# A change to a kernel

A Trainium2 kernel in Tile. Each change is traced through the code before it is run; then its result is given, and at the end why.

## The inputs

From the reference program:

~~~python
kernel_name = 'mk_xattn_ffn_d2_seqx_r8_87b434'
~~~

The reference program's inputs, by name, type and shape:

~~~text
x: float32 [32, 64, 512]
ctx_4096: float32 [32, 64, 512]
L0_xattn_Wq: float32 [512, 4096]
L0_xattn_bq: float32 [4096]
L0_xattn_Wkv: float32 [512, 2048]
L0_xattn_bkv: float32 [2048]
L0_xattn_Wo: float32 [4096, 512]
L0_xattn_bo: float32 [512]
L0_ffn_gate_w: float32 [512, 8]
L0_ffn_up_w: float32 [512, 1024]
L0_ffn_down_w: float32 [1024, 512]
L0_ffn_fc1_w: float32 [512, 256]
L0_ffn_fc2_w: float32 [256, 512]
L0_ffn_expert_w: float32 [256, 256]
L0_ffn_ln_gamma: float32 [512]
L0_ffn_ln_beta: float32 [512]
L1_xattn_wq: float32 [512, 512]
L1_xattn_wk: float32 [128, 512]
L1_xattn_wv: float32 [128, 512]
L1_xattn_wo: float32 [512, 512]
L1_xattn_ln_w: float32 [512]
L1_ffn_W_gate: float32 [512, 8]
L1_ffn_b_gate: float32 [8]
L1_ffn_W_e: float32 [8, 512, 512]
L1_ffn_b_e: float32 [8, 512]
~~~

## The kernel

This version passes the check below. Parts that the changes do not touch are left out, as marked.

~~~python
import math
from contextlib import ExitStack
import concourse.bass as bass
import concourse.tile as tile
from concourse import mybir
from concourse.masks import make_identity
from concourse._compat import with_exitstack
F32 = mybir.dt.float32
I32 = mybir.dt.int32
AF = mybir.ActivationFunctionType
ALU = mybir.AluOpType
AX = mybir.AxisListType
PSUM = bass.MemoryType.PSUM
P = 128
T = 2048
HID = 512
KT = HID // P
CH = 512
NC = T // CH
TT = CH // P
NG = 8
NE = 8
EPS = 1e-5
@with_exitstack
def layers(ctx: ExitStack, tc: tile.TileContext, a: dict, out: bass.AP):
    nc = tc.nc
    const = ctx.enter_context(tc.tile_pool(name="const", bufs=1))
    xpool = ctx.enter_context(tc.tile_pool(name="xres", bufs=1))
    work = ctx.enter_context(tc.tile_pool(name="work", bufs=2))
    small = ctx.enter_context(tc.tile_pool(name="small", bufs=4))
    psum = ctx.enter_context(tc.tile_pool(name="psum", bufs=2, space=PSUM))
    dram = ctx.enter_context(tc.tile_pool(name="dram", bufs=1, space=bass.MemoryType.DRAM))
    arena = xpool.tile([P, NE, KT, HID], F32, tag="arena", name="arena")
    def t8(name):
        return work.tile([P, 4, 512], F32, tag="t8", name=name, bufs=4)
    def t4(name):
        return work.tile([P, 2, 512], F32, tag="t4", name=name, bufs=3)
    def t2(name):
        return work.tile([P, 512], F32, tag="t2", name=name, bufs=7)
    def ps_mm(name):
        return psum.tile([P, 512], F32, tag="mm", name=name, bufs=4)
    def ps_sc(name):
        return psum.tile([P, 512], F32, tag="sc", name=name, bufs=2)
    def ps_tr(name):
        return psum.tile([P, 512], F32, tag="tr", name=name, bufs=2)
# ... lines 46 to 54 stand in the diff
    def rows(ap):
        return ap.rearrange("(k p) n -> p k n", p=P)
    def part(w, at, k, n):
        return w[:, at : at + k * n].rearrange("p (k n) -> p k n", k=k)
    def load_attn0(g):
        w = weights[:, g % 2]
        wq, wk = part(w, 0, KT, 512), part(w, 2048, KT, P)
        wv, wo = part(w, 2560, KT, P), part(w, 3072, 4, HID)
        nc.sync.dma_start(wk, rows(a["Wkv"][:, g * P : (g + 1) * P]))
        nc.sync.dma_start(wq, rows(a["Wq"][:, g * 512 : (g + 1) * 512]))
        nc.sync.dma_start(wv, rows(a["Wkv"][:, (NG + g) * P : (NG + g + 1) * P]))
        nc.sync.dma_start(wo, rows(a["Wo"][g * 512 : (g + 1) * 512, :]))
        return wq, wk, wv, wo
    def load_up():
        w = weights[:, 0]
        up, latent = part(w, 0, KT, 1024), part(w, 4096, KT, 256)
        nc.sync.dma_start(up, rows(a["up_w"]))
        return up, latent
    def fold_latent(dst):
        fc1 = t4("fc1").rearrange("p a (b n) -> p (a b) n", n=256)
        nc.sync.dma_start(fc1, rows(a["fc1_w"]))
        fc1T = t4("fc1T")
        for l in range(2):
            pt = ps_tr(f"pt_fc1_{l}")
# ... lines 79 to 84 left out
        nc.sync.dma_start(expert_w, rows(a["expert_w"]))
        for m in range(KT):
# ... lines 87 to 91 left out
            nc.scalar.copy(dst[:, m, :], pf[:, 0:256])
    def load_down():
        w = weights[:, 1]
        down, fc2 = part(w, 0, 8, HID), part(w, 4096, 2, HID)
        nc.sync.dma_start(down, rows(a["down_w"]))
        nc.sync.dma_start(fc2, rows(a["fc2_w"]))
        return down, fc2
    def load_attn1():
# ... lines 100 to 105 left out
        nc.sync.dma_start(wk, rows(a["wk1"]))
        nc.sync.dma_start(wv, rows(a["wv1"]))
        nc.sync.dma_start(wq, rows(a["wq1"]))
        nc.sync.dma_start(wo, rows(a["wo1"]))
        return wq, wk, wv, wo, kT, vb
    def load_experts():
        for e in range(NE):
            nc.sync.dma_start(arena[:, e], rows(a["W_e"][e]))
    xs, ctxT = [], []
    for c in range(NC):
        for t in range(TT):
# ... lines 117 to 119 left out
            xs.append(x)
        if c == 0:
            w_next = load_attn0(0)
        ct = arena[:, NC + c]
        nc.sync.dma_start(ct, rows(a["ctxT"][:, c * CH : (c + 1) * CH]))
        ctxT.append(ct)
# ... lines 126 to 133 left out
    bo = constant("bo", [P, HID], a["bo"].broadcast_to([P, HID]))
    gate0 = constant("gate0", [P, KT, NE], rows(a["gate_w"]))
    ln_w = constant("ln_w", [P, KT], a["ln_wT"])
    gate1 = constant("gate1", [P, KT, NE], rows(a["W_gate"]))
    b_gate = constant("b_gate", [P, NE], a["b_gate"].broadcast_to([P, NE]))
    head_mask = const.tile([P, NG], F32, tag="head_mask", name="head_mask")
    nc.gpsimd.memset(head_mask, 1.0)
    nc.gpsimd.affine_select(
        out=head_mask, in_=head_mask, compare_op=ALU.is_ge, fill=0.0,
        base=0, pattern=[[-16, NG]], channel_multiplier=1,
    )
    nc.gpsimd.affine_select(
        out=head_mask, in_=head_mask, compare_op=ALU.is_ge, fill=0.0,
        base=15, pattern=[[16, NG]], channel_multiplier=-1,
    )
    half_mask = const.tile([P, 2], F32, tag="half_mask", name="half_mask")
    nc.gpsimd.memset(half_mask, 0.0)
    nc.gpsimd.memset(half_mask[0:64, 0:1], 1.0)
    nc.gpsimd.memset(half_mask[64:128, 1:2], 1.0)
    earlier = const.tile([P, NE, NE], F32, tag="earlier", name="earlier")
    nc.gpsimd.memset(earlier, 1.0)
    nc.gpsimd.affine_select(
        out=earlier, in_=earlier, compare_op=ALU.is_gt, fill=0.0,
        base=0, pattern=[[1, NE], [-1, NE]], channel_multiplier=0,
    )
    before = const.tile([P, P], F32, tag="before", name="before")
    nc.gpsimd.memset(before, 1.0)
    nc.gpsimd.affine_select(
        out=before, in_=before, compare_op=ALU.is_gt, fill=0.0,
        base=0, pattern=[[1, P]], channel_multiplier=-1,
    )
    ones = const.tile([P, P], F32, tag="ones", name="ones")
    nc.gpsimd.memset(ones, 1.0)
    steps = const.tile([P, 64], F32, tag="steps", name="steps")
    nc.gpsimd.iota(
        steps, pattern=[[1, 64]], base=0, channel_multiplier=0,
        allow_small_or_imprecise_dtypes=True,
    )
    GROUPS = [range(0, NC - 1), range(NC - 1, NC)]
    CAP = [len(cs) * CH for cs in GROUPS]
    NB = [2 * cap // P + NE - 1 for cap in CAP]
    xg = [dram.tile([NE * cap, HID], F32, name=f"xg{i}") for i, cap in enumerate(CAP)]
    yg = [dram.tile([nb * P, HID], F32, name=f"yg{i}") for i, nb in enumerate(NB)]
    start_row = const.tile([P, 2, NE], F32, tag="start_row", name="start_row")
    for i, cap in enumerate(CAP):
        nc.gpsimd.iota(
            start_row[:, i, :], pattern=[[cap, NE]], base=0, channel_multiplier=0,
            allow_small_or_imprecise_dtypes=True,
        )
    zero = const.tile([P, P], F32, tag="zero", name="zero")
    nc.gpsimd.memset(zero, 0.0)
    def clear_lists(e):
        for i, cap in enumerate(CAP):
            nc.sync.dma_start(
                xg[i][e * cap : (e + 1) * cap, :].rearrange("(p m) (k n) -> p (m k) n", p=P, n=P),
# ... lines 189 to 198 stand in the diff
        nc.vector.tensor_scalar(u, u, -0.5, 1.5, ALU.mult, ALU.add)
        nc.vector.tensor_tensor(y, y, u, ALU.mult)
        return y
    def row_stats(tiles, name):
        mv = small.tile([P, TT, 2], F32, tag="mv", name=f"mv_{name}")
        for t, x in enumerate(tiles):
            st = small.tile([P, 6], F32, tag="bnst", name=f"st_{name}_{t}")
            nc.vector.bn_stats(st, x)
            nc.vector.bn_aggr(mv[:, t, :], st)
        v = small.tile([P, TT], F32, tag="var", name=f"v_{name}")
        nc.vector.tensor_scalar(v, mv[:, :, 1], EPS, None, ALU.add)
        return mv, inv_sqrt(v, name)
    def normalized_T(c, name, res=None):
        tiles = xs[c * TT : (c + 1) * TT]
        mv, rstd = row_stats(tiles, name)
        if res is None:
            res = t8(f"fT_{name}")
        for t, x in enumerate(tiles):
            h = t2(f"h_{name}_{t}")
            nc.vector.tensor_scalar(
                h, x, mv[:, t, 0:1], rstd[:, t : t + 1], ALU.subtract, ALU.mult
            )
            pt = ps_tr(f"pt_{name}_{t}").rearrange("p (k n) -> p k n", k=KT)
            for k in range(KT):
# ... lines 223 to 229 stand in the diff
        nc.vector.tensor_reduce(mx, p3, AX.X, ALU.max)
        nc.vector.tensor_tensor(d3, p3, mx[:, :, None].broadcast_to([P, 8, 64]), ALU.subtract)
        nc.scalar.activation(dst, dst, AF.Exp, scale=scale)
        sm = small.tile([P, 8], F32, tag="sm", name=f"sm_{name}")
# ... lines 234 to 240 stand in the diff
    def q_pair(qT, p, b):
        return qT.rearrange("p a (b n) -> p (a b) n", n=P)[:, p * 8 + b, :]
    def add_to_x(i, ps):
        nc.vector.tensor_tensor(xs[i], ps, xs[i], ALU.add)
    hT = []
    def attn0_in(c):
        hT.append(normalized_T(c, f"a{c}", res=arena[:, c]))
        for t in range(TT):
            x = xs[c * TT + t]
            nc.gpsimd.tensor_tensor(x, x, bo, ALU.add)
    def attn0_keys(g, c, w):
        n = f"a{g}_{c}"
        pk = ps_mm(f"pk_{n}")
        accumulate_next(pk, [(w[1][:, k, :], ctxT[c][:, k, :]) for k in range(KT)])
        kT = t2(f"kT_{n}")
        nc.scalar.activation(kT, pk, AF.Identity, bias=bkv[:, g : g + 1])
        return kT
    def attn0_queries(g, c, w):
        n = f"a{g}_{c}"
        qT = t8(f"qT_{n}")
        for h in range(4):
            pq = ps_mm(f"pq_{n}_{h}")
            accumulate_next(
                pq, [(w[0][:, k, h * P : (h + 1) * P], hT[c][:, k, :]) for k in range(KT)]
            )
            nc.scalar.activation(
                q_heads(qT, h), pq.rearrange("p (b q) -> p b q", q=64),
                AF.Identity, bias=bq[:, 4 * g + h : 4 * g + h + 1],
            )
        return qT
    def attn0_values(g, c, w):
        n = f"a{g}_{c}"
        pv = ps_mm(f"pv_{n}")
        for t in range(TT):
            s = slice(t * P, (t + 1) * P)
            accumulate_next(pv[:, s], [(ctxT[c][:, k, s], w[2][:, k, :]) for k in range(KT)])
        v = t2(f"v_{n}")
        nc.vector.tensor_copy(v, pv)
        return v
    def attn0_scores(g, c, kT, qT):
        n = f"a{g}_{c}"
        at = t4(f"at_{n}")
        for p in range(2):
            sc = ps_sc(f"sc_{n}_{p}")
            for b in range(8):
                s = slice(b * 64, (b + 1) * 64)
                accumulate_next(sc[:, s], [(q_pair(qT, p, b), kT[:, s])])
            softmax(at[:, p, :], sc, 1.0 / math.sqrt(128), f"{n}_{p}")
        return at
    def attn0_turn(g, c, at):
        n = f"o{g}_{c}"
        atT = work.tile([P, TT, 2, P], F32, tag="t4", name=f"atT_{n}", bufs=3)
# ... lines 293 to 299 stand in the diff
        return atT
    def attn0_mix(g, c, v, atT):
        n = f"o{g}_{c}"
        oT = t8(f"oT_{n}")
        o5 = oT.rearrange("p h (t r q) -> p h t r q", t=TT, r=2)
        for u in range(2):
            po = [ps_mm(f"po_{n}_{u}_{r}") for r in range(2)]
            for i in range(2):
                t = 2 * u + i
                for r in range(2):
                    rr = slice(64 * r, 64 * r + 64)
                    accumulate_next(
                        po[r][:, i * 256 : (i + 1) * 256],
                        [(v[rr, t * P : (t + 1) * P], atT[rr, t, :, :])],
                    )
            for r in range(2):
                p4 = po[r].rearrange("p (t h q) -> p t h q", t=2, h=4)
                for i in range(2):
                    nc.vector.tensor_scalar(
                        o5[:, :, 2 * u + i, r, :], p4[:, i, :, :],
                        bkv[:, NG + g : NG + g + 1], None, ALU.add,
                    )
        return oT
    def attn0_out(g, c, w, oT):
        for t in range(TT):
            pp = ps_mm(f"pp_o{g}_{c}_{t}")
            accumulate_next(
# ... lines 327 to 330 left out
    last = None
    for i in range(NG * NC + 1):
        if i < NG * NC:
            g, c = divmod(i, NC)
            if c == 0:
                w = w_next
        if last is not None:
            gl, cl, wl, vl, atl = last
            atT = attn0_turn(gl, cl, atl)
        if i < NG * NC:
            kT = attn0_keys(g, c, w)
        if last is not None:
            oT = attn0_mix(gl, cl, vl, atT)
        if i < NG * NC:
            qT = attn0_queries(g, c, w)
            if g == 0 and c + 1 < NC:
                attn0_in(c + 1)
            v = attn0_values(g, c, w)
            at = attn0_scores(g, c, kT, qT)
        else:
            gamma, beta = arena[:, 0, 1, :], arena[:, 0, 2, :]
            nc.sync.dma_start(gamma, a["gamma"].broadcast_to([P, HID]))
            nc.sync.dma_start(beta, a["beta"].broadcast_to([P, HID]))
            up, latent = load_up()
            fold_latent(latent)
        if last is not None:
            attn0_out(gl, cl, wl, oT)
        if i < NG * NC:
            last = (g, c, w, v, at)
            if c == 0 and g + 1 < NG:
# ... lines 361 to 364 left out
    def ffn_in(c):
        n = f"f{c}"
        fT = normalized_T(c, n)
        lg = ps_tr(f"lg_{n}")
        for t in range(TT):
            accumulate(
                lg[:, t * NE : (t + 1) * NE],
                [(fT[:, k, t * P : (t + 1) * P], gate0[:, k, :]) for k in range(KT)],
            )
        logits = small.tile([P, TT, NE], F32, tag="lg", name=f"lgs_{n}")
        nc.vector.tensor_copy(
            logits, lg[:, : TT * NE].rearrange("p (t e) -> p t e", t=TT)
        )
        top = small.tile([P, TT, NE], F32, tag="top", name=f"top_{n}")
        for t in range(TT):
            nc.vector.max(top[:, t, :], logits[:, t, :])
        rw = small.tile([P, TT], F32, tag="rw", name=f"rw_{n}")
        nc.vector.tensor_tensor(rw, top[:, :, 0], top[:, :, 1], ALU.add)
        return fT, rw
    def ffn_up(c, fT):
        n = f"f{c}"
        hs = [t8(f"hs_{n}_{i}") for i in range(2)]
        for i in range(8):
# ... lines 388 to 393 left out
            nc.gpsimd.tensor_tensor(hs[i // 4][:, i % 4, :], r, r, ALU.mult)
# ... lines 395 to 402 left out
    def ffn_down(c, rw, hs, eo):
        n = f"f{c}"
        s8 = t8(f"s_{n}")
        for t in range(TT):
            s = slice(t * P, (t + 1) * P)
            pr = ps_sc(f"pr_{n}_{t}")
            accumulate(pr, [(eo[:, l, s], fc2[:, l, :]) for l in range(2)])
            rt = t2(f"rt_{n}_{t}")
            nc.scalar.activation(rt, pr, AF.Copy, scale=rw[:, t : t + 1])
            pd = ps_mm(f"pd_{n}_{t}")
            accumulate(pd, [(hs[i // 4][:, i % 4, s], down[:, i, :]) for i in range(8)])
            nc.vector.tensor_tensor(s8[:, t, :], pd, rt, ALU.add)
        mv, rstd = row_stats([s8[:, t, :] for t in range(TT)], f"{n}o")
        for t in range(TT):
            y = s8[:, t, :]
            nc.vector.tensor_scalar(
                y, y, mv[:, t, 0:1], rstd[:, t : t + 1], ALU.subtract, ALU.mult
            )
            nc.gpsimd.tensor_tensor(y, y, gamma, ALU.mult)
            nc.gpsimd.tensor_tensor(y, y, beta, ALU.add)
            x = xs[c * TT + t]
            nc.gpsimd.tensor_tensor(x, x, y, ALU.add)
    ready = ffn_in(0)
    for c in range(NC):
        fT, rw = ready
# ... lines 428 to 433 stand in the diff
        n = f"k{c}"
        pk = ps_mm(f"pk_{n}")
        accumulate_next(pk, [(wk1[:, k, :], ctxT[c][:, k, :]) for k in range(KT)])
        nc.scalar.copy(kT1[c], pk)
        for u in range(2):
            pv = ps_mm(f"pv_{n}_{u}")
            for i in range(4):
                b = 4 * u + i
                for r in range(2):
                    accumulate_next(
                        pv[64 * r : 64 * r + 64, i * P : (i + 1) * P],
                        [
                            (ctxT[c][:, k, b * 64 : (b + 1) * 64], wv1[:, k, :])
                            for k in range(KT)
# ... lines 448 to 497 stand in the diff
        atT = t4(f"atT_{n}").rearrange("p a (b n) -> p (a b) n", n=P)
        atT = atT.rearrange("p (i r) n -> p i r n", r=2)
# ... lines 500 to 506 stand in the diff
        return atT
# ... lines 508 to 514 stand in the diff
                    atT[:, i, :, :],
                    start=True,
                    stop=True,
                    tile_position=(0, 32 * i),
                )
            )
        nc.scalar.copy(
            oT[:, :, (b % 2) * 64 : (b % 2) * 64 + 64],
            po[:, :256].rearrange("p (j q) -> p j q", j=4),
        )
    def attn1_out(c, t, oT):
        pp = ps_mm(f"pp_{c}_{t}")
        accumulate_next(pp, [(oT[:, j, :], wo1[:, j, :]) for j in range(4)])
        add_to_x(c * TT + t, pp)
    def attn1_queries(c, rT, qT, heads):
        for j in heads:
            pq = ps_mm(f"pq_b{c}_{j}")
            accumulate_next(
                pq, [(wq1[:, k, j * P : (j + 1) * P], rT[:, k, :]) for k in range(KT)]
            )
            nc.scalar.copy(q_heads(qT, j), pq.rearrange("p (b q) -> p b q", q=64))
    counts, slots = {}, {}
    def route_logits(c, fT):
        n = f"e{c}"
        lg = ps_tr(f"lg_{n}")
        for t in range(TT):
            accumulate_next(
                lg[:, t * NE : (t + 1) * NE],
# ... lines 543 to 567 stand in the diff
        i = 0 if c in GROUPS[0] else 1
        cnt = ps_tr(f"cnt_{n}")
        k2 = keep.rearrange("p t e -> p (t e)")
# ... lines 571 to 587 stand in the diff
        i = 0 if c in GROUPS[0] else 1
        for t in tiles:
            for r in range(2):
                nc.gpsimd.indirect_dma_start(
                    out=xg[i],
                    out_offset=bass.IndirectOffsetOnAxis(ap=at[:, r, t : t + 1], axis=0),
                    in_=h[:, t, :],
                    in_offset=None,
# ... lines 596 to 654 stand in the diff
            v = nc.values_load(
                bi[0:1, 1, j : j + 1], engines=[mybir.EngineType.SP],
                min_val=0, max_val=NE * CAP[i] - P,
                skip_runtime_bounds_check_because="an expert's list and a block within it",
            )
            nc.sync.dma_start(xr[:, j - j0, :], xg[i][bass.ds(v, P), :])
        return xr
# ... lines 662 to 668 stand in the diff
        nc.scalar.copy(xT, pt)
        return xT
    def block_expert(i, j, xT, bi):
        n = f"{i}_{j}"
        v = [
            nc.values_load(
                bi[0:1, 0, j : j + 1], engines=[e], min_val=0, max_val=NE - 1,
                skip_runtime_bounds_check_because="a count of lists, cut at NE - 1",
            )
            for e in (mybir.EngineType.PE, mybir.EngineType.DVE)
        ]
        py = ps_mm(f"py_{n}")
        flat = arena.rearrange("p e k n -> p (e k) n")
        accumulate_next(
# ... lines 683 to 689 stand in the diff
        for r in range(2):
            nc.gpsimd.indirect_dma_start(
                out=ys[:, r, :],
                out_offset=None,
                in_=yg[i],
                in_offset=bass.IndirectOffsetOnAxis(ap=at[u][:, r, t : t + 1], axis=0),
# ... lines 696 to 751 stand in the diff
    qT = prep["qT"]
    for i in range(NI + 2):
        c, b = divmod(i, 8)
        if i + 1 < NI:
            kb[i + 1] = attn1_mask(*divmod(i + 1, 8))
        if i < NI:
            if b == 0:
                qT = prep["qT"]
            ats[i] = attn1_scores(c, b, qT, kb.pop(i))
        if 0 < i <= NI:
            atT = attn1_turn(*divmod(i - 1, 8), ats.pop(i - 1))
        if i > 1 and i % 2 == 1:
# ... lines 764 to 815 stand in the diff
    x, ctx_4096, L0_xattn_Wq, L0_xattn_bq, L0_xattn_Wkv, L0_xattn_bkv, L0_xattn_Wo,
    L0_xattn_bo, L0_ffn_gate_w, L0_ffn_up_w, L0_ffn_down_w, L0_ffn_fc1_w, L0_ffn_fc2_w,
    L0_ffn_expert_w, L0_ffn_ln_gamma, L0_ffn_ln_beta, L1_xattn_wq, L1_xattn_wk, L1_xattn_wv,
    L1_xattn_wo, L1_xattn_ln_w, L1_ffn_W_gate, L1_ffn_b_gate, L1_ffn_W_e, L1_ffn_b_e,
):
    import numpy as np
    import concourse.bacc as bacc
    from concourse.bass_utils import run_bass_kernel_spmd
    laid = {
        "x": x.reshape(T, HID),
        "ctxT": ctx_4096.reshape(T, HID).T,
        "Wq": L0_xattn_Wq,
        "bqT": L0_xattn_bq.reshape(32, P).T,
        "Wkv": L0_xattn_Wkv,
        "bkvT": L0_xattn_bkv.reshape(16, P).T,
        "Wo": L0_xattn_Wo,
        "bo": L0_xattn_bo.reshape(1, HID),
        "gate_w": L0_ffn_gate_w,
        "up_w": L0_ffn_up_w,
        "down_w": L0_ffn_down_w,
        "fc1_w": L0_ffn_fc1_w,
        "fc2_w": L0_ffn_fc2_w,
        "expert_w": L0_ffn_expert_w,
        "gamma": L0_ffn_ln_gamma.reshape(1, HID),
        "beta": L0_ffn_ln_beta.reshape(1, HID),
        "wq1": L1_xattn_wq.reshape(NG, 4, 16, HID).transpose(3, 1, 0, 2).reshape(HID, HID),
        "wk1": L1_xattn_wk.T,
        "wv1": L1_xattn_wv.T,
        "wo1": L1_xattn_wo.reshape(HID, NG, 4, 16).transpose(2, 1, 3, 0).reshape(HID, HID),
        "ln_wT": L1_xattn_ln_w.reshape(KT, P).T,
        "W_gate": L1_ffn_W_gate,
        "b_gate": L1_ffn_b_gate.reshape(1, NE),
# ... lines 848 to 863 left out
~~~

## The check

Each version is built for the chip and then run in the instruction-level simulator with its race detector on. The run must end, and the outputs must be finite and agree with the reference within bounds. A version can fail by a data race, a semaphore race, a deadlock, NaN or inf, wrong values, a read of memory that it has not written, or a refusal by the build. The simulator fills memory that was never written with NaN and refuses most reads of bytes that still belong to an earlier tile. Tile gives a tile its slot at its first write; tiles of one tag take their slots in the order in which the code first writes them, while other ready work may be reordered; a deadlock over slots is found when the kernel is built. The race detector takes semaphore waits and drains, with what follows from them, as order. Queue order serves between TensorE's matmuls and transposes, except in the row-tile case below; on another engine it does not order a compute instruction's write after an earlier compute instruction's read, whatever the distance. It also counts as data races, when nothing orders them, two engines on one PSUM bank and 32-partition quadrant, reads included; two matmuls from different row tiles of one tiling mode into one bank and quadrant; and two Pool instructions in which different Q7 cores both read or both write the same 16 partitions, the cores being counted from each operand's start partition. A wait on an engine's compute instruction covers its earlier compute instructions. Most reads of SBUF or PSUM bytes last written under another tensor's name are refused, padding included.

## Change 1, to the kernel above

~~~diff
--- before.py
+++ after.py
@@ -46,9 +46,11 @@
     def accumulate(ps, pairs):
         for i, (lhsT, rhs) in enumerate(pairs):
             nc.tensor.matmul(ps, lhsT, rhs, start=(i == 0), stop=(i == len(pairs) - 1))
+    def pin(ins):
+        return tc.keep_in_program_order(ins)
     def accumulate_next(ps, pairs):
         for i, (lhsT, rhs) in enumerate(pairs):
-            tc.keep_in_program_order(
+            pin(
                 nc.tensor.matmul(ps, lhsT, rhs, start=(i == 0), stop=(i == len(pairs) - 1))
             )
     weights = xpool.tile([P, 2, 5120], F32, tag="weights", name="weights")
@@ -189,10 +191,8 @@
                 zero[:, None, :].broadcast_to([P, cap // P * KT, P]),
             )
     def inv_sqrt(v, name):
-        s = small.tile([P, TT], F32, tag="sqrt", name=f"sq_{name}")
-        nc.scalar.activation(s, v, AF.Sqrt)
         y = small.tile([P, TT], F32, tag="rsqrt", name=f"rs_{name}")
-        nc.vector.reciprocal(y, s)
+        nc.vector.tensor_scalar(y, v, -0.5, None, ALU.pow)
         u = small.tile([P, TT], F32, tag="newton", name=f"nw_{name}")
         nc.vector.tensor_tensor(u, v, y, ALU.mult)
         nc.vector.tensor_tensor(u, u, y, ALU.mult)
@@ -223,7 +223,7 @@
                 nc.tensor.transpose(pt[:, k, :], h[:, k * P : (k + 1) * P], ident)
             nc.scalar.copy(res[:, :, t * P : (t + 1) * P], pt)
         return res
-    def softmax(dst, ps, scale, name, last=nc.vector):
+    def softmax(dst, ps, scale, name):
         d3 = dst.rearrange("p (g m) -> p g m", g=8)
         p3 = ps.rearrange("p (g m) -> p g m", g=8)
         mx = small.tile([P, 8], F32, tag="mx", name=f"mx_{name}")
@@ -234,7 +234,17 @@
         nc.vector.tensor_reduce(sm, d3, AX.X, ALU.add)
         rs = small.tile([P, 8], F32, tag="rs", name=f"rs_{name}")
         nc.vector.reciprocal(rs, sm)
-        last.tensor_tensor(d3, d3, rs[:, :, None].broadcast_to([P, 8, 64]), ALU.mult)
+        nc.vector.tensor_tensor(d3, d3, rs[:, :, None].broadcast_to([P, 8, 64]), ALU.mult)
+    def chunk_stats(c, name, rms=False):
+        mv, rstd = row_stats(xs[c * TT : (c + 1) * TT], name)
+        if rms:
+            ms = small.tile([P, TT], F32, tag="ms", name=f"ms_{name}")
+            nc.vector.tensor_tensor(ms, mv[:, :, 1], rstd, ALU.mult)
+            nc.vector.tensor_tensor(ms, ms, rstd, ALU.mult)
+            nc.vector.tensor_scalar(ms, ms, EPS, None, ALU.add)
+            r = inv_sqrt(ms, f"{name}r")
+            nc.vector.tensor_tensor(rstd, rstd, r, ALU.mult)
+        return mv, rstd
     def q_heads(qT, h):
         v = qT.rearrange("p a (b n) -> p (a b) n", n=P)
         return v[:, (h // 2) * 8 : (h // 2) * 8 + 8, (h % 2) * 64 : (h % 2) * 64 + 64]
@@ -293,7 +303,7 @@
         for p in range(2):
             pt = ps_tr(f"pt_{n}_{p}").rearrange("p (t n) -> p t n", t=TT)
             for t in range(TT):
-                tc.keep_in_program_order(
+                pin(
                     nc.tensor.transpose(pt[:, t, :], at[:, p, t * P : (t + 1) * P], ident)
                 )
             nc.scalar.copy(atT[:, :, p, :], pt)
@@ -428,6 +438,8 @@
         hs, eo = ffn_up(c, fT)
         if c + 1 < NC:
             ready = ffn_in(c + 1)
+        else:
+            stats_b0 = chunk_stats(0, "b0", rms=True)
         ffn_down(c, rw, hs, eo)
     wq1, wk1, wv1, wo1, kT1, vb1 = load_attn1()
     def attn1_keys(c):
@@ -448,50 +460,61 @@
                         ],
                     )
             b = 4 * u
-            nc.vector.tensor_tensor(
-                vb1[c][:, b : b + 4, :].rearrange("p b (g h d) -> p (b g) h d", h=2, d=16),
-                pv.rearrange("p (b h d) -> p b h d", h=2, d=16),
-                half_mask[:, None, :, None].broadcast_to([P, 16, 2, 16]),
-                ALU.mult,
-            )
-    def chunk_stats(c, name, rms=False):
-        mv, rstd = row_stats(xs[c * TT : (c + 1) * TT], name)
-        if rms:
-            ms = small.tile([P, TT], F32, tag="ms", name=f"ms_{name}")
-            nc.vector.tensor_tensor(ms, mv[:, :, 1], rstd, ALU.mult)
-            nc.vector.tensor_tensor(ms, ms, rstd, ALU.mult)
-            nc.vector.tensor_scalar(ms, ms, EPS, None, ALU.add)
-            r = inv_sqrt(ms, f"{name}r")
-            nc.vector.tensor_tensor(rstd, rstd, r, ALU.mult)
-        return mv, rstd
+            pin(
+                nc.vector.tensor_tensor(
+                    vb1[c][:, b : b + 4, :].rearrange("p b (g h d) -> p (b g) h d", h=2, d=16),
+                    pv.rearrange("p (b h d) -> p b h d", h=2, d=16),
+                    half_mask[:, None, :, None].broadcast_to([P, 16, 2, 16]),
+                    ALU.mult,
+                )
+            )
     def norm_row(c, t, stats, h):
         mv, rstd = stats
-        nc.vector.tensor_scalar(
-            h, xs[c * TT + t], mv[:, t, 0:1], rstd[:, t : t + 1], ALU.subtract, ALU.mult
+        pin(
+            nc.vector.tensor_scalar(
+                h, xs[c * TT + t], mv[:, t, 0:1], rstd[:, t : t + 1], ALU.subtract, ALU.mult
+            )
         )
     def turn_row(t, h, res, name):
         pt = ps_tr(f"pt_{name}_{t}").rearrange("p (k n) -> p k n", k=KT)
         for k in range(KT):
-            tc.keep_in_program_order(
+            pin(
                 nc.tensor.transpose(pt[:, k, :], h[:, k * P : (k + 1) * P], ident)
             )
         nc.scalar.copy(res[:, :, t * P : (t + 1) * P], pt)
     def attn1_mask(c, b):
         kb = t2(f"kb_{c}_{b}")
-        nc.gpsimd.tensor_tensor(
-            kb.rearrange("p (g m) -> p g m", g=NG),
-            kT1[c][:, None, b * 64 : (b + 1) * 64].broadcast_to([P, NG, 64]),
-            head_mask[:, :, None].broadcast_to([P, NG, 64]),
-            ALU.mult,
+        pin(
+            nc.gpsimd.tensor_tensor(
+                kb.rearrange("p (g m) -> p g m", g=NG),
+                kT1[c][:, None, b * 64 : (b + 1) * 64].broadcast_to([P, NG, 64]),
+                head_mask[:, :, None].broadcast_to([P, NG, 64]),
+                ALU.mult,
+            )
         )
         return kb
     def attn1_scores(c, b, qT, kb):
         n = f"b{c}_{b}"
         at = t4(f"at_{n}")
+        sc = [ps_sc(f"sc_{n}_{p}") for p in range(2)]
+        d3 = [at[:, p, :].rearrange("p (g m) -> p g m", g=NG) for p in range(2)]
+        rs = [None, None]
         for p in range(2):
-            sc = ps_sc(f"sc_{n}_{p}")
-            accumulate_next(sc, [(q_pair(qT, p, b), kb)])
-            softmax(at[:, p, :], sc, 0.25, f"{n}_{p}", nc.gpsimd)
+            accumulate_next(sc[p], [(q_pair(qT, p, b), kb)])
+        for p in range(2):
+            p3 = sc[p].rearrange("p (g m) -> p g m", g=NG)
+            mx = small.tile([P, NG], F32, tag="mx", name=f"mx_{n}_{p}")
+            pin(nc.vector.tensor_reduce(mx, p3, AX.X, ALU.max))
+            mx = mx[:, :, None].broadcast_to([P, NG, 64])
+            pin(nc.vector.tensor_tensor(d3[p], p3, mx, ALU.subtract))
+            nc.scalar.activation(at[:, p, :], at[:, p, :], AF.Exp, scale=0.25)
+        for p in range(2):
+            sm = small.tile([P, NG], F32, tag="sm", name=f"sm_{n}_{p}")
+            pin(nc.vector.tensor_reduce(sm, d3[p], AX.X, ALU.add))
+            rs = small.tile([P, NG], F32, tag="rs", name=f"rs_{n}_{p}")
+            pin(nc.vector.reciprocal(rs, sm))
+            rs = rs[:, :, None].broadcast_to([P, NG, 64])
+            pin(nc.gpsimd.tensor_tensor(d3[p], d3[p], rs, ALU.mult))
         return at
     def attn1_turn(c, b, at):
         n = f"v{c}_{b}"
@@ -500,7 +523,7 @@
         for p in range(2):
             pt = ps_tr(f"pt_{n}_{p}").rearrange("p (t n) -> p t n", t=4)
             for i in range(4):
-                tc.keep_in_program_order(
+                pin(
                     nc.tensor.transpose(pt[:, i, :], at[:, p, i * P : (i + 1) * P], ident)
                 )
             nc.scalar.copy(atT[:, :, p, :], pt)
@@ -508,7 +531,7 @@
     def attn1_mix(c, b, atT, oT):
         po = ps_mm(f"po_{c}_{b}")
         for i in range(4):
-            tc.keep_in_program_order(
+            pin(
                 nc.tensor.matmul(
                     po[32 * i : 32 * i + 32, :256],
                     vb1[c][:, b, 32 * i : 32 * i + 32],
@@ -543,25 +566,27 @@
                 [(fT[:, k, t * P : (t + 1) * P], gate1[:, k, :]) for k in range(KT)],
             )
         logits = small.tile([P, TT, NE], F32, tag="lg", name=f"lgs_{n}")
-        nc.vector.tensor_tensor(
-            logits,
-            lg[:, : TT * NE].rearrange("p (t e) -> p t e", t=TT),
-            b_gate[:, None, :].broadcast_to([P, TT, NE]),
-            ALU.add,
+        pin(
+            nc.vector.tensor_tensor(
+                logits,
+                lg[:, : TT * NE].rearrange("p (t e) -> p t e", t=TT),
+                b_gate[:, None, :].broadcast_to([P, TT, NE]),
+                ALU.add,
+            )
         )
         rank = small.tile([P, TT, NE], F32, tag="rank", name=f"rank_{n}", bufs=2)
         for t in range(TT):
             other = logits[:, t, None, :].broadcast_to([P, NE, NE])
             own = logits[:, t, :, None].broadcast_to([P, NE, NE])
             same = small.tile([P, NE, NE], F32, tag="same", name=f"same_{n}_{t}", bufs=2)
-            nc.vector.tensor_tensor(same, other, own, ALU.is_equal)
-            nc.vector.tensor_tensor(same, same, earlier, ALU.mult)
+            pin(nc.vector.tensor_tensor(same, other, own, ALU.is_equal))
+            pin(nc.vector.tensor_tensor(same, same, earlier, ALU.mult))
             over = small.tile([P, NE, NE], F32, tag="over", name=f"over_{n}_{t}", bufs=2)
-            nc.vector.tensor_tensor(over, other, own, ALU.is_gt)
-            nc.vector.tensor_tensor(over, over, same, ALU.add)
-            nc.vector.tensor_reduce(rank[:, t, :], over, AX.X, ALU.add)
+            pin(nc.vector.tensor_tensor(over, other, own, ALU.is_gt))
+            pin(nc.vector.tensor_tensor(over, over, same, ALU.add))
+            pin(nc.vector.tensor_reduce(rank[:, t, :], over, AX.X, ALU.add))
         keep = small.tile([P, TT, NE], F32, tag="keep", name=f"keep_{n}")
-        nc.vector.tensor_scalar(keep, rank, 1.5, None, ALU.is_lt)
+        pin(nc.vector.tensor_scalar(keep, rank, 1.5, None, ALU.is_lt))
         return keep
     def route_places(c, keep):
         n = f"e{c}"
@@ -571,17 +596,17 @@
         accumulate_next(cnt[:, 0:32], [(before, k2)])
         accumulate_next(cnt[:, 32:64], [(ones, k2)])
         tot = small.tile([P, 2, TT, NE], F32, tag="tot", name=f"tot_{n}", bufs=2)
-        nc.vector.tensor_copy(tot, cnt[:, 0:64].rearrange("p (i t e) -> p i t e", i=2, t=TT))
+        pin(nc.vector.tensor_copy(tot, cnt[:, 0:64].rearrange("p (i t e) -> p i t e", i=2, t=TT)))
         run = small.tile([P, TT + 1, NE], F32, tag="run", name=f"run_{n}", bufs=2)
         if i in counts:
-            nc.vector.tensor_copy(run[:, 0, :], counts[i])
+            pin(nc.vector.tensor_copy(run[:, 0, :], counts[i]))
         else:
-            nc.vector.memset(run[:, 0, :], 0.0)
-        for t in range(TT):
-            nc.vector.tensor_tensor(run[:, t + 1, :], run[:, t, :], tot[:, 1, t, :], ALU.add)
+            pin(nc.vector.memset(run[:, 0, :], 0.0))
+        for t in range(TT):
+            pin(nc.vector.tensor_tensor(run[:, t + 1, :], run[:, t, :], tot[:, 1, t, :], ALU.add))
         counts[i] = run[:, TT, :]
         pos = small.tile([P, TT, NE], F32, tag="pos", name=f"pos_{n}")
-        nc.vector.tensor_tensor(pos, tot[:, 0], run[:, 0:TT, :], ALU.add)
+        pin(nc.vector.tensor_tensor(pos, tot[:, 0], run[:, 0:TT, :], ALU.add))
         slots[c] = (pos, keep)
         return chosen(pos, keep, start_row[:, i, :], n)
     def route_rows(c, h, at, tiles):
@@ -596,59 +621,72 @@
                 )
     def chosen(pos, keep, offset, name):
         q = small.tile([P, TT, NE], F32, tag="q", name=f"q_{name}", bufs=2)
-        nc.vector.tensor_tensor(q, pos, offset[:, None, :].broadcast_to([P, TT, NE]), ALU.add)
-        nc.vector.tensor_tensor(q, q, keep, ALU.mult)
+        pin(nc.vector.tensor_tensor(q, pos, offset[:, None, :].broadcast_to([P, TT, NE]), ALU.add))
+        pin(nc.vector.tensor_tensor(q, q, keep, ALU.mult))
         two = small.tile([P, 2, TT], F32, tag="two", name=f"two_{name}", bufs=2)
-        nc.vector.tensor_reduce(two[:, 1, :], q, AX.X, ALU.max)
-        nc.vector.tensor_reduce(two[:, 0, :], q, AX.X, ALU.add)
-        nc.vector.tensor_tensor(two[:, 0, :], two[:, 0, :], two[:, 1, :], ALU.subtract)
+        pin(nc.vector.tensor_reduce(two[:, 1, :], q, AX.X, ALU.max))
+        pin(nc.vector.tensor_reduce(two[:, 0, :], q, AX.X, ALU.add))
+        pin(nc.vector.tensor_tensor(two[:, 0, :], two[:, 0, :], two[:, 1, :], ALU.subtract))
         at = small.tile([P, 2, TT], I32, tag=f"at_{name}", name=f"at_{name}", bufs=1)
-        nc.vector.tensor_copy(at, two)
+        pin(nc.vector.tensor_copy(at, two))
         return at
     def close_lists(i):
         n = f"l{i}"
         top = CAP[i] // P
-        lst = small.tile([P, 3, NE], F32, tag="lst", name=f"lst_{n}", bufs=1)
+        lst = small.tile([P, 3, NE], F32, tag="lst", name=f"lst_{n}", bufs=2)
         cmp = small.tile([P, NE, 12], F32, tag="cmp", name=f"cmp_{n}", bufs=1)
-        nc.vector.tensor_scalar(lst[:, 2, :], counts[i], 1.0 / P, None, ALU.mult)
-        nc.vector.tensor_tensor(
-            cmp[:, :, 0:top],
-            lst[:, 2, :, None].broadcast_to([P, NE, top]),
-            steps[:, None, 0:top].broadcast_to([P, NE, top]),
-            ALU.is_gt,
-        )
-        nc.vector.tensor_reduce(lst[:, 0, :], cmp[:, :, 0:top], AX.X, ALU.add)
-        nc.vector.tensor_tensor(
-            cmp[:, :, 0:NE], lst[:, 0, None, :].broadcast_to([P, NE, NE]), earlier, ALU.mult
-        )
-        nc.vector.tensor_reduce(lst[:, 1, :], cmp[:, :, 0:NE], AX.X, ALU.add)
-        nc.vector.tensor_tensor(lst[:, 2, :], lst[:, 0, :], lst[:, 1, :], ALU.add)
+        pin(nc.vector.tensor_scalar(lst[:, 2, :], counts[i], 1.0 / P, None, ALU.mult))
+        pin(
+            nc.vector.tensor_tensor(
+                cmp[:, :, 0:top],
+                lst[:, 2, :, None].broadcast_to([P, NE, top]),
+                steps[:, None, 0:top].broadcast_to([P, NE, top]),
+                ALU.is_gt,
+            )
+        )
+        pin(nc.vector.tensor_reduce(lst[:, 0, :], cmp[:, :, 0:top], AX.X, ALU.add))
+        pin(
+            nc.vector.tensor_tensor(
+                cmp[:, :, 0:NE], lst[:, 0, None, :].broadcast_to([P, NE, NE]), earlier, ALU.mult
+            )
+        )
+        pin(nc.vector.tensor_reduce(lst[:, 1, :], cmp[:, :, 0:NE], AX.X, ALU.add))
+        pin(nc.vector.tensor_tensor(lst[:, 2, :], lst[:, 0, :], lst[:, 1, :], ALU.add))
         nb = NB[i]
         own = small.tile([1, 32, NE], F32, tag="own", name=f"own_{n}", bufs=1)[:, 0:nb, :]
         blk = small.tile([1, 4, 32], F32, tag="blk", name=f"blk_{n}", bufs=1)[:, :, 0:nb]
-        nc.vector.tensor_tensor(
-            own,
-            lst[0:1, 2, None, :].broadcast_to([1, nb, NE]),
-            steps[0:1, 0:nb, None].broadcast_to([1, nb, NE]),
-            ALU.is_le,
-        )
-        nc.vector.tensor_reduce(blk[:, 0, :], own, AX.X, ALU.add)
-        nc.vector.tensor_scalar(blk[:, 0, :], blk[:, 0, :], float(NE - 1), None, ALU.min)
-        nc.vector.tensor_tensor(
-            own, own, lst[0:1, 0, None, :].broadcast_to([1, nb, NE]), ALU.mult
-        )
-        nc.vector.tensor_reduce(blk[:, 1, :], own, AX.X, ALU.add)
-        nc.vector.tensor_tensor(blk[:, 1, :], steps[0:1, 0:nb], blk[:, 1, :], ALU.subtract)
-        nc.vector.tensor_scalar(
-            blk[:, 1, :], blk[:, 1, :], float(top - 1), float(P), ALU.min, ALU.mult
-        )
-        nc.vector.tensor_scalar(blk[:, 2, :], blk[:, 0, :], float(CAP[i]), None, ALU.mult)
-        nc.vector.tensor_tensor(blk[:, 1, :], blk[:, 1, :], blk[:, 2, :], ALU.add)
+        pin(
+            nc.vector.tensor_tensor(
+                own,
+                lst[0:1, 2, None, :].broadcast_to([1, nb, NE]),
+                steps[0:1, 0:nb, None].broadcast_to([1, nb, NE]),
+                ALU.is_le,
+            )
+        )
+        pin(nc.vector.tensor_reduce(blk[:, 0, :], own, AX.X, ALU.add))
+        pin(nc.vector.tensor_scalar(blk[:, 0, :], blk[:, 0, :], float(NE - 1), None, ALU.min))
+        pin(
+            nc.vector.tensor_tensor(
+                own, own, lst[0:1, 0, None, :].broadcast_to([1, nb, NE]), ALU.mult
+            )
+        )
+        pin(nc.vector.tensor_reduce(blk[:, 1, :], own, AX.X, ALU.add))
+        pin(nc.vector.tensor_tensor(blk[:, 1, :], steps[0:1, 0:nb], blk[:, 1, :], ALU.subtract))
+        pin(
+            nc.vector.tensor_scalar(
+                blk[:, 1, :], blk[:, 1, :], float(top - 1), float(P), ALU.min, ALU.mult
+            )
+        )
+        pin(nc.vector.tensor_scalar(blk[:, 2, :], blk[:, 0, :], float(CAP[i]), None, ALU.mult))
+        pin(nc.vector.tensor_tensor(blk[:, 1, :], blk[:, 1, :], blk[:, 2, :], ALU.add))
         bi = small.tile([1, 2, 32], I32, tag="bi", name=f"bi_{n}", bufs=2)[:, :, 0:nb]
-        nc.vector.tensor_copy(bi, blk[:, 0:2, :])
+        pin(nc.vector.tensor_copy(bi, blk[:, 0:2, :]))
+        return bi, lst
+    def token_rows(i, lst):
+        n = f"l{i}"
         off = small.tile([P, NE], F32, tag="off", name=f"off_{n}", bufs=1)
-        nc.vector.tensor_scalar(off, lst[:, 1, :], float(P), None, ALU.mult)
-        return bi, [chosen(*slots[c], off, f"{n}_{c}") for c in GROUPS[i]]
+        pin(nc.vector.tensor_scalar(off, lst[:, 1, :], float(P), None, ALU.mult))
+        return [chosen(*slots[c], off, f"{n}_{c}") for c in GROUPS[i]]
     def load_rows(i, j0, bi):
         xr = t8(f"xr_{i}_{j0}")
         for j in range(j0, min(j0 + 4, NB[i])):
@@ -662,7 +700,7 @@
     def block_turn(i, j, xr):
         pt = ps_tr(f"px_{i}_{j}").rearrange("p (k n) -> p k n", k=KT)
         for k in range(KT):
-            tc.keep_in_program_order(
+            pin(
                 nc.tensor.transpose(pt[:, k, :], xr[:, j % 4, k * P : (k + 1) * P], ident)
             )
         xT = t2(f"xT_{i}_{j}").rearrange("p (k n) -> p k n", k=KT)
@@ -683,7 +721,7 @@
             py, [(xT[:, k, :], flat[:, bass.ds(v[0] * KT + k, 1), :]) for k in range(KT)]
         )
         y = t2(f"y_{n}")
-        nc.vector.tensor_tensor(y, py, be1[:, bass.ds(v[1], 1), :], ALU.add)
+        pin(nc.vector.tensor_tensor(y, py, be1[:, bass.ds(v[1], 1), :], ALU.add))
         nc.scalar.activation(y, y, AF.Relu, scale=0.5)
         nc.scalar.dma_start(yg[i][j * P : (j + 1) * P, :], y)
     def gather(i, u, t, at, ys):
@@ -696,56 +734,61 @@
             )
     def combine(c, t, ys):
         x = xs[c * TT + t]
-        nc.vector.tensor_tensor(ys[:, 0, :], ys[:, 0, :], ys[:, 1, :], ALU.add)
-        nc.vector.tensor_tensor(x, x, ys[:, 0, :], ALU.add)
+        pin(nc.vector.tensor_tensor(ys[:, 0, :], ys[:, 0, :], ys[:, 1, :], ALU.add))
+        pin(nc.vector.tensor_tensor(x, x, ys[:, 0, :], ALU.add))
         nc.sync.dma_start(out[(c * TT + t) * P : (c * TT + t + 1) * P, :], x)
     for k in range(KT):
         nc.scalar.activation(wq1[:, k, :], wq1[:, k, :], AF.Copy, scale=ln_w[:, k : k + 1])
     prep = {}
     def queries_step(c, step):
         n = f"b{c}"
-        if step == 0:
+        if step == "stats":
             prep["stats"] = chunk_stats(c, n, rms=True)
-        elif step in (1, 2):
-            if step == 1:
+        elif step in ("rows0", "rows2"):
+            if step == "rows0":
                 prep["rT"] = t8(f"rT_{n}")
-            for t in (2 * step - 2, 2 * step - 1):
+            t0 = int(step[-1])
+            for t in (t0, t0 + 1):
                 h = t2(f"h_{n}_{t}")
                 norm_row(c, t, prep["stats"], h)
                 turn_row(t, h, prep["rT"], n)
-        elif step == 3:
-            prep["qT"] = t8(f"qT_{n}")
-            attn1_queries(c, prep["rT"], prep["qT"], (0, 1))
-        elif step == 4:
-            attn1_queries(c, prep["rT"], prep["qT"], (2, 3))
+        else:
+            if step == "head0":
+                prep["qT"] = t8(f"qT_{n}")
+            attn1_queries(c, prep["rT"], prep["qT"], (int(step[-1]),))
     def route_step(c, step):
         n = f"e{c}"
-        if step == 0:
+        if step == "stats":
             prep["e"] = chunk_stats(c, n)
-        elif step == 1:
+        elif step == "rows":
             prep["h"], prep["fT"] = t8(f"h_{n}"), t8(f"fT_{n}")
             for t in range(TT):
                 norm_row(c, t, prep["e"], prep["h"][:, t, :])
-        elif step == 2:
+        elif step == "turn":
             for t in range(TT):
                 turn_row(t, prep["h"][:, t, :], prep["fT"], n)
-        elif step == 3:
+        elif step == "logits":
             prep["keep"] = route_logits(c, prep["fT"])
-        elif step == 4:
+        elif step == "places":
             prep["at"] = route_places(c, prep["keep"])
-        elif step in (5, 6):
-            route_rows(c, prep["h"], prep["at"], (2 * step - 10, 2 * step - 9))
-    queries_step(0, 0)
+        else:
+            t0 = int(step[-1])
+            route_rows(c, prep["h"], prep["at"], (t0, t0 + 1))
+    prep["stats"] = stats_b0
     attn1_keys(0)
+    for step in ("rows0", "rows2"):
+        queries_step(0, step)
     attn1_keys(1)
-    queries_step(0, 1)
-    queries_step(0, 2)
+    for step in ("head0", "head1", "head2", "head3"):
+        queries_step(0, step)
     attn1_keys(2)
-    queries_step(0, 3)
-    queries_step(0, 4)
     attn1_keys(3)
     load_experts()
     be1 = weights[:, 0, 0 : NE * HID].rearrange("p (e n) -> p e n", e=NE)
+    QUERIES = [
+        ["stats"], [], ["rows0", "rows2"], ["head0"], ["head1"], [], ["head2"], ["head3"],
+    ]
+    ROUTE = [[], ["stats"], ["rows"], ["turn"], ["logits"], [], ["places"], ["send0", "send2"]]
     lists = []
     NI = 8 * NC
     kb, ats, oTs = {0: attn1_mask(0, 0)}, {}, {}
@@ -764,52 +807,53 @@
             cl, bl = divmod(i - 2, 8)
             attn1_out(cl, bl // 2, oTs.pop((i - 2) // 2))
         if i < NI:
-            if c > 0 and b in (1, 2, 3, 4, 5, 6, 7):
-                route_step(c - 1, b - 1)
-            if c + 1 < NC and b in (0, 4, 5, 6, 7):
-                queries_step(c + 1, (0, 4, 5, 6, 7).index(b))
+            for step in QUERIES[b] if c + 1 < NC else ():
+                queries_step(c + 1, step)
+            for step in ROUTE[b] if c > 0 else ():
+                route_step(c - 1, step)
             if c == NC - 1 and b == 1:
                 for e in range(NE):
                     nc.sync.dma_start(
                         be1[:, e, :], a["b_e"][e : e + 1, :].broadcast_to([P, HID])
                     )
             if c == NC - 1 and b == 6:
-                lists.append(close_lists(0))
+                lists.append([*close_lists(0)])
         if 0 < i <= NI:
             if (i - 1) % 2 == 0:
                 oTs[(i - 1) // 2] = t2(f"oT_{i - 1}").rearrange("p (j q) -> p j q", j=4)
             attn1_mix(*divmod(i - 1, 8), atT, oTs[(i - 1) // 2])
     blocks = [(0, j) for j in range(NB[0])] + [(1, j) for j in range(NB[1])]
-    first, xr = NB[0], {}
-    route_step(NC - 1, 0)
-    route_step(NC - 1, 1)
-    xT, done = None, 0
+    first, xr, turned, done, waiting = NB[0], {}, None, 0, []
+    between = {
+        0: ["stats"], 1: ["rows"], 4: ["turn"], 6: ["logits"], 9: ["places"], 10: ["send0", "send2"]
+    }
     for m in range(len(blocks) + 1):
+        xT = turned
         if m < len(blocks):
             i, j = blocks[m]
-            bi = lists[i][0]
             if j % 4 == 0:
-                xr[i] = load_rows(i, j, bi)
+                xr[i] = load_rows(i, j, lists[i][0])
             turned = block_turn(i, j, xr[i])
         if m > 0:
             il, jl = blocks[m - 1]
             block_expert(il, jl, xT, lists[il][0])
-        xT = turned
-        if m in (4, 5, 6):
-            route_step(NC - 1, m - 2)
-        elif m == 8:
-            route_step(NC - 1, 5)
-            route_step(NC - 1, 6)
-            lists.append(close_lists(1))
-        if m >= first + 3 and done < len(GROUPS[0]) * TT:
+        for step in between.get(m, ()):
+            route_step(NC - 1, step)
+        if m == 11:
+            lists.append([*close_lists(1)])
+        elif m == 13:
+            rows_of = [token_rows(i, lists[i][1]) for i in range(2)]
+        if m > first + 2 and done < len(GROUPS[0]) * TT:
             u, t = divmod(done, TT)
             ys = t4(f"ys_{u}_{t}")
-            gather(0, u, t, lists[0][1], ys)
-            combine(GROUPS[0][u], t, ys)
+            gather(0, u, t, rows_of[0], ys)
+            waiting.append((GROUPS[0][u], t, ys))
             done += 1
+        while waiting and (len(waiting) > 2 or m == len(blocks)):
+            combine(*waiting.pop(0))
     ys = [t8(f"ys_{t}") for t in range(2)]
     for t in range(TT):
-        gather(1, 0, t, lists[1][1], ys[t // 2][:, 2 * (t % 2) : 2 * (t % 2) + 2, :])
+        gather(1, 0, t, rows_of[1], ys[t // 2][:, 2 * (t % 2) : 2 * (t % 2) + 2, :])
     for t in range(TT):
         combine(NC - 1, t, ys[t // 2][:, 2 * (t % 2) : 2 * (t % 2) + 2, :])
 def kernel(
~~~

### Trace

1. Hunks in diff order.
 - `pin` wraps `tc.keep_in_program_order`; `accumulate_next` uses it (TensorE).
 - `inv_sqrt`: the Sqrt activation and reciprocal become one `ALU.pow`; tag "sqrt" goes.
 - `softmax` loses `last`; `chunk_stats` moves up with the same body.
 - The `attn0_turn` transposes use `pin`.
 - `stats_b0` is made before `ffn_down(3)`; tags mv, bnst, var, rsqrt, newton, ms.
 - `attn1_keys`, `norm_row`, `turn_row`, `attn1_mask`: pinned.
 - `attn1_scores`: both "sc" tiles are taken first and the softmax is inlined, pinned.
 - `attn1_turn`, `attn1_mix`: pinned.
 - Routing (`route_logits`, `route_places`, `chosen`, `close_lists`): VectorE work pinned; lst bufs 1 to 2; `token_rows` is split off.
 - `block_turn`, `block_expert`, `combine`: pinned.
 - `queries_step` and `route_step` take names; the `QUERIES` and `ROUTE` tables move steps between trips, touching tags t8, t2, tr, mm.
 - The block loop: `between`, `waiting`, the t4 ys tiles and the shift of `token_rows`.

2. `inv_sqrt`. `nc.vector.tensor_scalar(y, v, -0.5, None, ALU.pow)` reads v, written just before by `tensor_scalar(v, mv[:, :, 1], EPS, ...)`, and writes a fresh y in SBUF. v is positive through EPS. The Newton line `u * -0.5 + 1.5` refines y as before. The operands are SBUF fp32 with one immediate, and the removed s has no other printed reader. It closes on those lines.

3. `stats_b0`. Are the rows of chunk 0 final when c = 3? `ffn_down(0)` last changes `xs[0..3]` in trip 0, and `chunk_stats(0, ...)` reads them in trip 3, so Tile's tracked write orders the read. Its rstd is one "rsqrt" tile of four. In the call the tag takes two tiles, and `ffn_down(3)` takes a third; `QUERIES[0]` comes only after the "rows0" and "rows2" of chunk 0 have read it. It closes.

4. `attn1_scores`. `sc = [ps_sc(...) for p in range(2)]` uses both "sc" buffers (bufs=2). The next trip's first matmul waits for the max and subtract of this trip, which depend on nothing later. `d3[p]` is written by the subtract, then by Exp, then read by the sum, then written by the Pool multiply; the data edges serialise them. `rs = [None, None]` is dead, overwritten inside the loop. It closes.

5. `close_lists` and `token_rows`. Is lst for i = 0 still held when `token_rows` reads it at m = 13? lst has bufs=2 and exactly two calls, so both tiles keep a slot. `off` has bufs=1 under tag "off"; the second call's write waits for the three or one `chosen` readers of the first, which precede it. It closes.

6. The t8 tag under the new tables: bufs=4 by `tag="t8", name=name, bufs=4`. Tiles of this tag in the layer 1 loop: rT and qT (queries), h and fT (route). Question: how many are live at once?
 - c = 0 (i = 0..7): qT(0) is live and route has no steps. b = 2 first-writes rT(1), b = 3 first-writes qT(1). Three live at most, with rT(0) ended by the head steps before the loop. Fine.
 - c = 1, i = 8, 9: qT(0) is over after `attn1_scores(0, 7, ...)` and rT(1) is over after "head3" at i = 7. Live: qT(1).
 - i = 10 (b = 2): `QUERIES[2]` runs "rows0", "rows2", so `turn_row` first-writes rT(2). `ROUTE[2]` runs "rows": `prep["h"], prep["fT"] = t8(...), t8(...)`, and `norm_row` first-writes h(e0). fT is not written yet. Live: qT(1), rT(2), h. Three.
 - i = 11 (b = 3): the `QUERIES` loop stands first. "head0" makes qT(2), whose first write is `nc.scalar.copy(q_heads(qT, j), ...)`. Live: four. Then `ROUTE[3]` is "turn", where `nc.scalar.copy(res[:, :, t * P : ...], pt)` is the first write of fT(e0). That is the fifth.

7. Which of the four can be released before fT gets a slot?
 - qT(1): read by `attn1_scores(1, b, qT, ...)` through b = 7 (i = 15), since `qT = prep["qT"]` is only taken at b = 0.
 - rT(2): `attn1_queries` reads all k of rT in every head step, the last "head3" at b = 7.
 - h(e0): read by `route_rows` in "send0", "send2" at b = 7, which need `prep["at"]` from "places" at b = 6, which needs `keep` from "logits" at b = 4, which reads fT.
 - qT(2): its readers are the scores of c = 2.
 No slot comes free unless TensorE goes on to i = 15, or logits have run.

8. Can TensorE pass the blocked step? At i = 12, `ROUTE[4]` runs "logits": `accumulate_next(lg[...], [(fT[:, k, ...], gate1[:, k, :]) ...])`, pinned. The matmuls of `attn1_scores(1, 7, ...)` and of "head3" are also issued through `accumulate_next`, hence pinned, and stand later in the code. Being kept in program order on TensorE they follow the logits matmuls. Logits wait for fT's copies, the copies wait for a t8 slot, and the slot waits for scores or head3 matmuls behind logits. The turns tighten it sooner: `ps_tr` has bufs=2, so the third `turn_row` transposes of i = 11 wait for the first pt, whose only reader is the blocked copy.

9. Does reordering escape it? Giving fT its slot before qT(2) would let logits release fT at b = 4, but tiles of one tag are first written in code order, and "head0" precedes "turn" in trip 11. The ACT copies are unpinned, yet that does not change the order of slots. The old schedule shows the contrast: queries step 1 (rT) ran at b = 4 after logits, and step 3 (qT) at b = 6, so fT was gone before qT came and the count stayed at four.

10. Remaining places. In the tail loop, `xT = turned` is taken before the new `block_turn`, so block m-1 is used as before. `waiting` holds at most three ys tiles before a `combine`, and t4 has bufs=3, so the next gather waits for the oldest combine, already issued. The table has "send" at m = 10 before `close_lists(1)` at m = 11, and blocks of list 1 begin at m = `NB[0]` = 2*1536/128 + 7 = 31, later than 11. `rows_of` exists from m = 13, before m = 34. These close.

11. Weighing. No fault found in the arithmetic, in memory initialisation or in operand legality precedes the slot cycle. The five live t8 tiles against four buffers at c = 1, b = 3 do not depend on timing: every holder waits on TensorE work pinned behind the logits that need the fifth tile. The forecast is a deadlock over slots, found when the kernel is built.

Verdict before the run: it deadlocks (chance of passing: 4 in 100).

### Result

The version deadlocked.

~~~text
DeadlockException: Deadlock detected!
Tile fT_e0_7259 (needed by I-7326, InstTensorCopy from kernel.py::484) is waiting for a slot of tag 't8' of pool 'work' (bufs=4); all of that tag's slots are held by h_e0_7258, qT_b1_6814, qT_b2_7314, rT_b2_7225.
Tile pt_e0_2_7333 (needed by I-7334, InstMatmult from kernel.py::482) is waiting for a slot of tag 'tr' of pool 'psum' (bufs=2); all of that tag's slots are held by pt_e0_0_7321, pt_e0_1_7327.
If the tiles on a line above must be live at the same time, raise bufs= for their tag or give some of them another tag.
  line 904, in kernel: with tile.TileContext(nc) as tc:
~~~

## Trying a fix

Steps 6 and 7 found this: fT_e0 is the fifth 't8' tile beside h_e0, qT_b1, qT_b2 and rT_b2; the two held 'tr' tiles follow. `QUERIES[3]` set it off. The repair places "head0" after "logits", keeping the four buffers.

~~~diff
--- before.py
+++ after.py
@@ -787,5 +787,5 @@
     be1 = weights[:, 0, 0 : NE * HID].rearrange("p (e n) -> p e n", e=NE)
     QUERIES = [
-        ["stats"], [], ["rows0", "rows2"], ["head0"], ["head1"], [], ["head2"], ["head3"],
+        ["stats"], [], ["rows0", "rows2"], [], [], ["head0", "head1"], ["head2"], ["head3"],
     ]
     ROUTE = [[], ["stats"], ["rows"], ["turn"], ["logits"], [], ["places"], ["send0", "send2"]]
~~~

At b = 3 fT takes the fourth slot beside qT(c), rT(c+1) and h. The logits at b = 4 are its last readers, so qT(c+1) can take that slot at b = 5. "head3" stays at b = 7, before the next chunk's scores. Trip 5 now takes two query tiles of "mm", each freed by its copy. The remaining risk is a fault in the block loop that the deadlock hid; its t8, t4 and small counts fit. Chance of passing: 87 in 100.

The patched version was refused by the build.

~~~text
DOES NOT COMPILE: (TensorScalarPtr: I-176)Source Kernel "kernel:"File "kernel.py",line 195 [INTERNAL_ERROR] [NCC_IXCG864] ISA check failed
 6# 0x000055997C45759B in bin/walrus_driver
[cut]
~~~

### A second try, on top of the first

The first try's fault is gone: the message names no tile or slot. A second fault that the deadlock hid now shows. `TensorScalarPtr: I-176` at line 195 fails the ISA check, NCC_IXCG864; the rest is cut. Counting down the last header of the diff, line 193 is `def inv_sqrt`, 194 allocates y, and 195 is `nc.vector.tensor_scalar(y, v, -0.5, None, ALU.pow)`. Step 2 passed that line on its values and operands, not on its encoding. The message does not tell which field is refused; the other printed one-operation `tensor_scalar` calls use other operations, so `ALU.pow` in this form is the likely one. It is the only printed use. The repair must supply the starting value in accepted instructions: the Sqrt activation and reciprocal of the passing kernel, here both into y, so that the "sqrt" tag stays removed.

~~~diff
--- before.py
+++ after.py
@@ -193,5 +193,6 @@
     def inv_sqrt(v, name):
         y = small.tile([P, TT], F32, tag="rsqrt", name=f"rs_{name}")
-        nc.vector.tensor_scalar(y, v, -0.5, None, ALU.pow)
+        nc.scalar.activation(y, v, AF.Sqrt)
+        nc.vector.reciprocal(y, y)
         u = small.tile([P, TT], F32, tag="newton", name=f"nw_{name}")
         nc.vector.tensor_tensor(u, v, y, ALU.mult)
~~~

Both instructions stood in the version that passed; only the in-place output is new. The reciprocal waits for the activation through y, and the Newton lines follow with the same arithmetic as before. No tile or byte is added, and "rsqrt" keeps its four buffers and code order. The code generator may have stopped at its first refusal, so another could follow, but no other changed instruction has a new operation. Races in the moved schedule remain possible. Chance of passing: 87 in 100.

The patched version passed the check.

The run bears out both cures: "head0" after "logits", and the ALU power out. Which field the build refused stays unproven, and the patched version was not run on a chip. No buffer and no pin is added. Given up: query heads 0 and 1 share trip 5, and the statistics use ScalarE again. The second try says "the last header of the diff"; the count uses `@@ -189,10 +191,8 @@`, the header of the second hunk of change 1. The first try put the remaining risk in the block loop; the second fault lay in `inv_sqrt`.

## Why change 1 failed

Two rules decide it. From the stated slot order: a tile needs a free buffer of its tag at its first write, so where all buffers are held, at least one holder's release must not depend on that write. Before change 1 the logits preceded both query tiles of the next chunk. From the second message: the build checks an instruction's encoding, which sound arithmetic does not settle. Before change 1 an activation and a reciprocal stood there.

On a chip. The build stops while the instructions are being ordered, so no program exists and nothing reaches a chip.

The trace in hindsight. The forecast of a slot deadlock was right. Step 6 gave the count, steps 7 to 9 showed that no holder could be released before that write, and the wait with which step 8 ends is the second wait in the message.

Step 2 was wrong to say "It closes on those lines" for `ALU.pow`: the build refused that line once the deadlock was gone. Step 11 repeats the slip with no fault found in "operand legality". Positive input and a single immediate do not show that an operation can be encoded.

Step 5 is loose: "the three or one `chosen` readers of the first". The first call is for i = 0, and `GROUPS[0]` holds three chunks, so it is three.

Step 8 rests on how `keep_in_program_order` acts, which is not printed; the deadlock fits it. The lines that steps 3, 4, 5 and 10 closed ran in the patched version, which passed as a whole; none was tested alone.

To carry over. When steps are moved between trips of a loop, count the live tiles of each shared tag at every first write. Where they fill its buffers, check whether the last readers of every one of them wait, through data, slots or kept order, for that write. Check a new operation's legality apart from its arithmetic: a deadlock found first can hide its refusal.
